# A change to a kernel

A Trainium2 kernel in raw Bass. Each change is traced through the code before it is run; then its result is given, and at the end why.

## The inputs

From the reference program:

~~~python
kernel_name = 'mk_recurrent_d1_jaxref_r4_6749d9'
~~~

The reference program's inputs, by name, type and shape:

~~~text
L0_attn_x: float32 [8, 512, 512]
L0_attn_Wq: float32 [512, 512]
L0_attn_bq: float32 [512]
L0_attn_Wk: float32 [512, 512]
L0_attn_bk: float32 [512]
L0_attn_Wv: float32 [512, 512]
L0_attn_bv: float32 [512]
L0_attn_Wo: float32 [512, 512]
L0_attn_bo: float32 [512]
L0_ffn_SU_ug: float32 [512]
L0_ffn_SU_dp: float32 [2048]
L0_ffn_Wscale_ug: float32 [4096]
L0_ffn_Wscale_dp: float32 [512]
L0_ffn_W_up: float32 [2048, 512]
L0_ffn_W_gate: float32 [2048, 512]
L0_ffn_W_down: float32 [512, 2048]
~~~

## The kernel

This version passes the check below. Parts that the changes do not touch are left out, as marked.

~~~python
from contextlib import ExitStack
import concourse.bass as bass
from concourse import mybir
F32 = mybir.dt.float32
F16 = mybir.dt.float16
BF16 = mybir.dt.bfloat16
I32 = mybir.dt.int32
ALU = mybir.AluOpType
ACT = mybir.ActivationFunctionType
AX_X = mybir.AxisListType.X
REDUCE_MAX = bass.bass_isa.ReduceOp.max
P = 128
CHUNKS, T, D = 8, 512, 512
F = 2048
HEAD_DIM = D // 16
KB = D // P
TB = T // P
NI = F // P
EPS = 1e-5
PAIRS = CHUNKS // 2
FP = NI // 2
QKV_GROUPS = 6
GROUPS = QKV_GROUPS + 2 * FP
PIECES = GROUPS + 2
LOADS = PIECES + 2 * KB
RING, LATER_RING = (1, 2, 3, 4, 0), (1, 2, 3, 4)
X_SCALE = 256.0
# ... lines 28 to 39 left out
HI, LO = 0, 1
B11, B21, B22, T1, T2, T3, T4 = range(7)
# ... lines 42 to 44 left out
P1, P6, P7, P4, P5, P3, P2 = range(7)
# ... lines 46 to 54 left out
C11, C22, C21, C12 = range(4)
GATE_ORDER = [(d, j) for j in (C11, C22, C21, C12) for d in range(2)]
OUT_ORDER = [(d, j) for d in range(2) for j in (C11, C22, C21, C12)]
# ... lines 58 to 63 left out
SEVEN_FROM, SEVEN = 2, 6
REST = FP - SEVEN
REST_BANKS = (6, 7)
R11, R21, R22, R12 = range(7, 11)
DOWN_SLOTS = (P1, P2, P6, P7, P5, R11, P4, P3)
DOWN_ORDER = [(d, m) for ms in ((P1, P2), (P6,), (P7,), (P5,), (R11,), (R21,), (R22,), (R12,), (P4,), (P3,))
              for d in range(2) for m in ms]
# ... lines 71 to 76 stand in the diff
FOLD_DOWN_AT, TAKE_DOWN_AT = (8, 10, 12, 13), (9, 11, 13, 14)
DOWN_HIGH_AT, DOWN_LOW_AT = 14, 15
# ... lines 79 to 86 left out
for _i in range(1, FP):
# ... lines 88 to 113 left out
ORDER = [at for g in range(PIECES) for at in group_order(g)]
def products_to(p, g, m):
    return len(ORDER) * (p - 1) + ORDER.index((g, m)) + 1
# ... lines 117 to 130 left out
ALL_LOADS = [(p, n) for p in range(1, PAIRS) for n in range(LOADS)]
def loads_into(p, n):
    to = ALL_LOADS.index((p, n)) + 1
# ... lines 134 to 148 left out
def build(nc, x, x_t, wk_t, wv_t, wq_t, wo_t, ug_t, down_t, vecs, ident_in, hada_in, signs_in, out):
# ... lines 150 to 158 stand in the diff
        def sem(name):
            return ctx_stack.enter_context(nc.semaphore(name))
        h_all = sb("h_all", [P, FP * 2048])
        raw_ug = h_all[:, :].rearrange("p (i m k n) -> p i m k n", i=FP, m=2, k=KB)
        h_late = h_all[:, 2048 * (FP - 2):].bitcast(F16)
        h = h_all[:, :].bitcast(F16).rearrange("p (i t s n) -> p i t s n", i=FP, t=4, s=2)
        ring = sb("ring", [P, 5, 4096], F16)
        xops = sb("xops", [P, 2, 2, 7, 512], F16)
        work = sb("work", [P, 15, 512])
        x_ln, t_sums = work[:, 0:8, :], work[:, 8:12, :]
        spread = work[:, 8:12, :].rearrange("p (m c) n -> p m c n", m=2)
        ctx = sb("ctx", [P, 9, 512])
# ... lines 171 to 226 left out
        bv_in = sb("bv_in", [P, KB])
        s_ugw, i_ugw = sb("s_ugw", [P, 4]), sb("i_ugw", [P, 4])
        s_ug, s_w, i_ug, i_w = s_ugw[:, 0:2], s_ugw[:, 2:4], i_ugw[:, 0:2], i_ugw[:, 2:4]
        su_out = sb("su_out", [P, 2, KB])
        su2, bound = sb("su2", [P, 1]), sb("bound", [P, NI])
        s_h, i_h = sb("s_h", [P, NI]), sb("i_h", [P, NI])
        gate_out, up_out = sb("gate_out", [P, NI]), sb("up_out", [P, NI])
        coef_down = sb("coef_down", [P, NI])
        coef_e = sb("coef_e", [P, NI])
        s_d, i_d, d_out = sb("s_d", [P, 1]), sb("i_d", [P, 1]), sb("d_out", [P, KB])
        stats = sb("stats", [P, 2 * TB, 6])
# ... lines 238 to 244 stand in the diff
        bank = [ctx_stack.enter_context(nc.psum_tensor(f"bank{i}", [P, 512], F32)) for i in range(8)]
# ... lines 246 to 249 left out
        mean_root_made, mean_root_stored, spread_loaded = sem("mean_root_made"), sem("mean_root_stored"), sem("spread_loaded")
        attn_raw_loaded = [sem(f"attn_raw_loaded{m}") for m in range(4)]
        ug_loaded = [sem(f"ug_loaded{i}") for i in range(FP)]
# ... lines 253 to 260 left out
        df_stored = sem("df_stored")
        unit_loaded = [sem(f"unit_loaded{u}") for u in range(2)]
# ... lines 263 to 287 left out
        plain_done, product_done = sem("plain_done"), sem("product_done")
# ... lines 289 to 293 left out
        unit_summed, unit_hi, unit_made = sem("unit_summed"), sem("unit_hi"), sem("unit_made")
# ... lines 295 to 297 left out
        quad_done, down_done, o_done = sem("quad_done"), sem("down_done"), sem("o_done")
# ... lines 299 to 328 left out
        def rest_weight(slot, half, e, i, s):
            at = 2048 * half + 256 * (REST * e + i - SEVEN) + 128 * s
            return ring[:, slot, at:at + 128]
        def unit_part(u, a):
# ... lines 333 to 339 stand in the diff
            return unit_sums(u)[:, o // 2, 256 * (o % 2):256 * (o % 2) + 256].rearrange("p (k n) -> p k n", k=2)
        def unit_out(u):
            return unit_part(u, 2).rearrange("p c (m s n) -> p c m s n", m=4, s=2)
        def raw_down(e):
            return ring[:, 3 + e % 2, :].bitcast(F32).rearrange("p (k n) -> p k n", k=NI)
        def free_tokens(b0, b1, dt):
            return xops[:, :, :, b0:b1, :].rearrange("p a s b n -> p (a s) (b n)").bitcast(dt)
        fly_down = free_tokens(T3, T4 + 1, F32).rearrange("p r (k n) -> p r k n", k=KB)
# ... lines 348 to 391 left out
        def wait_taken(eng, p, g, j):
            kind = kind_of(g)
# ... lines 394 to 401 left out
        def wait_free(eng, p, g, j):
# ... lines 403 to 405 left out
            if g >= GROUPS and p >= SEVEN_FROM:
                eng.wait_ge(seven_done, down_to(p, 1, P3))
# ... lines 408 to 417 left out
            kind = kind_of(g - 3)
# ... lines 419 to 427 left out
        def tile_in(eng, p, g, j):
# ... lines 429 to 431 left out
            if j == C21:
                eng.wait_ge(product_done, products_to(p, g, P4))
# ... lines 434 to 437 left out
        def _(sp):
# ... lines 439 to 460 left out
            def load_first_quad(n):
# ... lines 462 to 464 left out
                elif n >= 2:
                    sp.wait_ge(quad_done, n - 1)
                src = scr_d[QUADS[n % KB], :, :, :].rearrange("p e n -> p (e n)")
                sp.dma_start(ring[:, 3 + n % 2, :], src).then_inc(slot_loaded[3 + n % 2], 16)
            def wait_used(p, n):
                if n < GROUPS:
                    sp.wait_ge(product_done, products_to(p, n, P3))
# ... lines 472 to 474 left out
                elif p >= SEVEN_FROM:
                    sp.wait_ge(product_done, products_to(p, n - 2 * KB, P3))
                elif n < GROUPS + KB:
                    sp.wait_ge(quad_done, 2 * KB * p + n - GROUPS + 1)
                elif n < PIECES + KB:
                    sp.wait_ge(product_done, products_to(p, n - KB, P3))
                else:
                    sp.wait_ge(quad_done, 2 * KB * p + n - PIECES + 1)
            def load_seven(p, n):
                slot, m = slot_of(p, n), DOWN_SLOTS[n - GROUPS]
                if p == SEVEN_FROM:
                    for u in range(2):
                        sp.wait_ge(unit_stored[u], 16 * UNITS)
                if m == R11:
                    to = ring[:, slot, :].rearrange("p (c e n) -> p c e n", c=2, e=KB)
# ... lines 490 to 493 left out
                to = ring[:, slot, 0:512 * SEVEN].rearrange("p (d n) -> p d n", d=2)
                a = FACTORS[m][0]
                if a < A11:
                    for d in range(2):
                        sp.dma_start(to[:, d, :], scr_s[a, :, d, :]).then_inc(slot_loaded[slot], 16)
                    return
                r, half = ((0, 0), (0, 1), (1, 1))[a - A11]
                sp.dma_start(to[:, :, 0:1024], scr_d[2 * half, :, 2 * r:2 * r + 2, :]).then_inc(slot_loaded[slot], 16)
                sp.dma_start(to[:, :, 1024:256 * SEVEN], scr_d[2 * half + 1, :, 2 * r:2 * r + 2, 0:1024 - 256 * REST]) \
                    .then_inc(slot_loaded[slot], 16)
            def load(p, n):
# ... lines 505 to 508 left out
                elif slot in (3, 4):
                    sp.wait_ge(quad_done, 7 + slot - 3)
# ... lines 511 to 531 left out
                sp.dma_start(ring[:, slot, :], src).then_inc(slot_loaded[slot], 16)
            def load_x(p):
# ... lines 534 to 546 stand in the diff
                        sp.wait_ge(out_stored[t], 16 * c)
                        if c >= 2 and c % 2 == 0:
                            sp.wait_ge(product_done, products_to(c // 2, PIECES - 1, P3))
# ... lines 550 to 555 left out
                    sp.dma_start(out[c, t * P:(t + 1) * P, :], x_res[:, t, :]).then_inc(out_stored[t], 16)
            def load_pair_res(p):
                for c in range(2):
                    for t in range(TB):
                        sp.dma_start(res_of(2 * p + c, t), x_t[2 * p + c, :, t, :]).then_inc(res_loaded[c], 16)
            def store_pair(p):
                for n, (d, j) in enumerate(OUT_ORDER):
                    c, t = 2 * p + CHUNK_OF[j], d + 2 * ROW_OF[j]
                    sp.wait_ge(out_ready, 8 * p + n + 1)
                    sp.dma_start(out[c, t * P:(t + 1) * P, :], res_of(c, t)).then_inc(out_stored[t], 16)
            for c in FIRST_CHUNKS:
                for t in range(TB):
                    sp.dma_start(x_ln[:, TB * c + t, :], x[c, t * P:(t + 1) * P, :]) \
# ... lines 569 to 583 left out
            for n in range(GROUPS):
# ... lines 585 to 597 left out
                if n == GROUPS - 3:
                    sp.wait_ge(flown, FP)
# ... lines 600 to 607 left out
                         ring[:, 0, :].rearrange("p (g n) -> p g n", g=2)).then_inc(o_stored, 16)
            load_res(0)
# ... lines 610 to 615 stand in the diff
            load_first_quad(2 * KB - 1)
            for p in range(1, PAIRS):
                for n in range(LOADS):
                    load(p, n)
                    if n == (len(RING) if p < SEVEN_FROM else len(LATER_RING)) - 1:
                        if p <= SEVEN_FROM:
                            store(2 * p - 1)
# ... lines 623 to 628 stand in the diff
                    load_res(2 * p)
                    store(2 * p)
                    load_res(2 * p + 1)
                else:
                    load_pair_res(p)
            store_pair(PAIRS - 1)
            for t in range(TB):
                sp.wait_ge(out_stored[t], 16 * CHUNKS)
        @block.gpsimd
        def _(pool):
            pool.memset(minus_half[:, :], -0.5).then_inc(halves_set, 1)
            pool.wait_ge(halves_set, 1)
            def rstd_of(p):
                pool.wait_ge(var_ready, p)
                pool.tensor_tensor(rstd[:, :], var_eps[:, :], minus_half[:, :], ALU.pow).then_inc(rstd_ready, 1)
            def all_max(a, b):
                return pool.partition_all_reduce(amax_all[:, a:b], amax[:, a:b], P, REDUCE_MAX)
            def load_stats(p, c):
                if c:
                    pool.wait_ge(stats_taken, 2 * p - 1)
                elif p == 1:
                    pool.wait_ge(piece_made, GROUPS)
                    for s in range(4):
                        pool.wait_ge(stage_stored[s], 16 * FP)
# ... lines 653 to 658 left out
                pool.partition_all_reduce(ctx_max_all[:, :], ctx_max[:, 8:9], P, REDUCE_MAX) \
                    .then_inc(ctx_max_all_ready, 1)
# ... lines 661 to 678 stand in the diff
                to = scr_s[:, :, d, 512 * q:512 * q + 512].rearrange("o p n -> p o n")
                for a in range(2):
                    pool.dma_start(to[:, 2 * a:2 * a + 2, :],
                                   unit_part(u, 2)[:, a, :].rearrange("p (o n) -> p o n", o=2)).then_inc(unit_stored[u % 2], 16)
            def load_blocks(n):
                if n == S_RING:
                    pool.wait_ge(quad_done, 2 * KB)
# ... lines 686 to 725 left out
            for p in range(1, PAIRS):
                if 1 < p < PAIRS - 1:
                    load_stats(p + 1, 0)
                    load_stats(p + 1, 1)
                if p < PAIRS - 1:
# ... lines 731 to 742 stand in the diff
                act.wait_ge(attn_raw_loaded[m], 16)
# ... lines 744 to 747 left out
            def normalise_second(t):
                act.wait_ge(shift_made, 1)
                at = x_ln[:, TB * FIRST_CHUNKS[1] + t, :]
                act.activation(at, at, ACT.Identity, bias=shift[:, t:t + 1],
                               scale=rstd[:, TB * FIRST_CHUNKS[1] + t:TB * FIRST_CHUNKS[1] + t + 1]) \
                    .then_inc(xn_second_ready, 1)
            def first_x_high(a):
# ... lines 755 to 757 left out
                act.activation(xops[:, kk, HI, b, :], src[:, :], ACT.Copy).then_inc(x_hi, 1)
# ... lines 759 to 776 stand in the diff
                    act.wait_ge(plain_done, 4 * n - 8)
# ... lines 778 to 790 left out
            def ug_high(n, second):
                q, k0 = 2 * (n - QKV_GROUPS) + second, 0 if second else 2
                act.wait_ge(fold_done, q + 1)
                if q < 4:
                    act.wait_ge(normed, FP)
# ... lines 796 to 850 left out
            def down_high(e):
                for a in range(2):
                    act.wait_ge(d_scaled, 4 * e + 2 * a + 2)
                    if not a:
# ... lines 855 to 862 stand in the diff
                act.wait_ge(piece_stored[0], 16 * 8)
# ... lines 864 to 882 left out
            def unit_high(u):
                act.wait_ge(unit_summed, u + 1)
                if u >= 2:
# ... lines 886 to 891 stand in the diff
                wait_free(act, p, g, j)
                if g >= GROUPS:
                    take_o(p, g, j).then_inc(copied, 1)
                else:
                    act.activation(tile(g, j), chain_bank(g)[:, :], ACT.Copy).then_inc(copied, 1)
# ... lines 897 to 922 left out
            def hidden_high(p, g, j):
                i = (g - QKV_GROUPS) // 2
                act.wait_ge(h_made, 32 * p + 4 * i + j + 1)
                if p:
                    act.wait_ge(quad_done, 2 * KB * min(p, SEVEN_FROM))
# ... lines 928 to 931 left out
                if p == SEVEN_FROM:
                    for u in range(2):
                        act.wait_ge(unit_stored[u], 16 * UNITS)
# ... lines 935 to 938 left out
            def hidden_sums_high(p, i):
                g = QKV_GROUPS + 2 * i + 1
                act.wait_ge(hidden_summed, sums_of_hidden(p, i))
                act.activation(h[:, i, TILE_OF[C12], HI, :], tile(g, C12), ACT.Copy).then_inc(h_hi, 1)
# ... lines 943 to 948 left out
            def take(p, g, j):
                kind = kind_of(g)
# ... lines 951 to 958 left out
                elif kind == IS_O and j == C21:
                    act.wait_ge(product_done, products_to(p, g, P4))
# ... lines 961 to 988 left out
            def group(p, g):
# ... lines 990 to 996 left out
                if g and kind_of(g - 1) == IS_UP:
                    take(p, g - 1, C22)
                if g:
                    take(p, g - 1, C21)
                copy_sum(p, g, 2)
                if g + 1 < GROUPS:
                    copy_sum(p, g + 1, 0)
# ... lines 1004 to 1006 left out
                        load_late(late_sums(g - 1) + 1)
# ... lines 1008 to 1015 stand in the diff
                act.activation(down_tile(d, j), chain_bank(d)[:, :], ACT.Copy).then_inc(seven_copied, 1)
            def seven_gate(p, d, j):
# ... lines 1018 to 1021 left out
                else:
                    act.wait_ge(seven_summed, down_summed_to(p, d, {C11: "11", C22: "22", C12: "12"}[j]))
                    src = down_tile(d, j)
                act.activation(down_tile(d, j), src, ACT.Silu, scale=d_out[:, t:t + 1]).then_inc(gate_ready, 1)
            def seven_and_o(p):
# ... lines 1027 to 1034 left out
                if p < PAIRS - 1:
                    x_high(p + 1, 0)
                    t_high(p + 1, 0)
                    x_high(p + 1, 1)
                    t_high(p + 1, 1)
                for d, j in GATE_ORDER:
                    seven_gate(p, d, j)
# ... lines 1042 to 1053 stand in the diff
                    if t < TB - 1:
                        act.wait_ge(down_done, 3 * c + t + 1)
                    else:
                        act.wait_ge(quad_done, KB * c + KB)
# ... lines 1058 to 1061 left out
            def take_out(c):
                act.wait_ge(out_scaled, 1)
                for t in range(TB):
# ... lines 1065 to 1067 left out
                    elif t == 0:
                        for s in range(4):
                            act.wait_ge(stage_stored[s], 16 * FP)
# ... lines 1071 to 1104 left out
            for p in range(1, PAIRS):
                for g in range(GROUPS):
                    group(p, g)
                for j in (C22, C21, C12):
                    take(p, GROUPS - 1, j)
                if p >= SEVEN_FROM:
                    seven_and_o(p)
                    continue
# ... lines 1113 to 1127 stand in the diff
            class Chain:
                def __init__(self, counter):
                    self.counter, self.n = counter, 0
                def after(self, ins):
                    self.n += 1
                    ins.then_inc(self.counter, 1)
                    dve.wait_ge(self.counter, self.n)
# ... lines 1135 to 1180 left out
            def first_inverse_root():
# ... lines 1182 to 1185 left out
                for _ in range(NEWTON_STEPS):
                    prep.after(dve.scalar_tensor_tensor(newton[:, :], rstd[:, :], -0.5, rstd[:, :], ALU.mult, ALU.mult))
                    prep.after(dve.tensor_tensor(newton[:, :], newton[:, :], var_eps[:, :], ALU.mult))
                    prep.after(dve.scalar_tensor_tensor(rstd[:, :], newton[:, :], 1.5, rstd[:, :], ALU.add, ALU.mult))
            def scale_root():
                prep.after(dve.tensor_scalar(rstd[:, :], rstd[:, :], X_SCALE, None, ALU.mult))
            def second_shift():
                at = slice(TB * FIRST_CHUNKS[1], TB * FIRST_CHUNKS[1] + TB)
                dve.scalar_tensor_tensor(shift[:, :], mean_var[:, at, 0], -1.0, rstd[:, at], ALU.mult, ALU.mult) \
                    .then_inc(shift_made, 1)
            def normalise(t):
                dve.tensor_scalar(x_ln[:, t, :], x_ln[:, t, :], mean_var[:, t, 0:1], rstd[:, t:t + 1],
                                  ALU.subtract, ALU.mult).then_inc(xn_ready, 1)
# ... lines 1199 to 1208 stand in the diff
                    dve.wait_ge(x_t_loaded[c], 16 * p)
                    at = x_ln[:, KB * c:KB * c + KB, :]
                    mean, root = (spread[:, m, c, :].unsqueeze(1).to_broadcast([P, KB, T]) for m in range(2))
                    prep.after(dve.tensor_tensor(at, at, mean, ALU.subtract))
                    dve.tensor_tensor(at, at, root, ALU.mult).then_inc(x_made, 1)
            def first_x_high(a):
                kk, b = FIRST_BLOCKS[a]
                dve.wait_ge(xp_done, a + 1)
                dve.tensor_scalar(xops[:, kk, HI, b, :], bank[X_BANKS[kk, b]][:, :], 1.0, None, ALU.mult) \
                    .then_inc(x_mid_hi, 1)
            def first_x_low(a):
# ... lines 1220 to 1225 left out
                last = dve.tensor_tensor(xops[:, kk, LO, b, :], src[:, :], xops[:, kk, HI, b, :], ALU.subtract)
                if a % 4 == 1:
                    last.then_inc(x_half, 1)
# ... lines 1229 to 1235 stand in the diff
                else:
                    dve.wait_ge(x_made, 2 * p)
                prep.after(dve.tensor_tensor(t_sums[:, 0, :], b12, b11, ALU.subtract))
# ... lines 1239 to 1248 stand in the diff
                dve.wait_ge(x_hi, len(HIGH_BY_ACT) + 3 * n + 3)
                for a in range(2):
                    b = T1 + 2 * a
                    last = dve.tensor_tensor(xops[:, kk, LO, b:b + 2, :], t_sums[:, 2 * a:2 * a + 2, :],
                                             xops[:, kk, HI, b:b + 2, :], ALU.subtract)
                last.then_inc(x_ready, 1)
            def add(p, g, j):
                at, m = ((right_bank(g), P2), (left_bank(g), P5), None, (left_bank(g), P3))[j]
                dve.wait_ge(product_done, products_to(p, g, m))
                dve.wait_ge(copied, 3 * nth(p, g) + (1, 3, 0, 2)[j])
                if g >= GROUPS:
                    dve.scalar_tensor_tensor(o_tile(p, g, j), at[:, :], o_out[:, 0:1], o_tile(p, g, j),
                                             ALU.mult, ALU.add) \
                        .then_inc(summed, 1)
                else:
                    dve.tensor_tensor(tile(g, j), at[:, :], tile(g, j), ALU.add).then_inc(summed, 1)
# ... lines 1265 to 1282 left out
            def context(p, g, j):
# ... lines 1284 to 1286 left out
                elif p > SEVEN_FROM:
                    dve.wait_ge(product_done, products_to(p - 1, PIECES - 1, P3))
# ... lines 1289 to 1302 left out
            def hidden_low(p, g, j):
# ... lines 1304 to 1308 left out
                dve.tensor_tensor(at[:, LO, :], tile(g, j), at[:, HI, :], ALU.subtract).then_inc(h_ready, 1)
            def hidden_sums(p, i, part):
                g = QKV_GROUPS + 2 * i + 1
                b11, b22, b21, b12 = (tile(g, j) for j in (C11, C22, C21, C12))
# ... lines 1313 to 1316 left out
                else:
                    dve.tensor_tensor(b11, b22, b11, ALU.subtract)
                    dve.tensor_tensor(b21, b21, b22, ALU.subtract).then_inc(hidden_summed, 1)
            def hidden_sums_low(p, i):
# ... lines 1321 to 1323 left out
                dve.tensor_tensor(at[:, LO, :], tile(g, C12), at[:, HI, :], ALU.subtract).then_inc(h_ready, 1)
# ... lines 1325 to 1328 left out
            def use(p, g, j):
                kind = kind_of(g)
# ... lines 1331 to 1350 left out
            def split_ctx(p, n):
# ... lines 1352 to 1358 left out
                dve.scalar_tensor_tensor(at[:, LO, :], ctx_f(n), s_c[:, 0:1], at[:, HI, :],
                                         ALU.mult, ALU.subtract).then_inc(ctx_split, 1)
            def ctx_sums(p, kk):
                b11, b12, b21, b22 = (ctx_f(4 * kk + n) for n in range(KB))
# ... lines 1363 to 1372 left out
                dve.tensor_tensor(s4, b21, s2, ALU.subtract).then_inc(ct_made, 1)
# ... lines 1374 to 1392 left out
            def weight_scale(m):
# ... lines 1394 to 1400 left out
                dve.sem_inc(attn_scaled, 1)
            def attn_low(n):
# ... lines 1403 to 1405 left out
                dve.scalar_tensor_tensor(at[:, LO, :, :, :], attn_rows(raw_attn[m], n // 3), s_attn[:, m:m + 1],
                                         at[:, HI, :, :, :], ALU.mult, ALU.subtract).then_inc(piece_made, 1)
# ... lines 1408 to 1414 left out
            def s_sums(n):
                src = s_raw(n)
                to = s_sum(n)
                a11, a12, a21, a22 = (src[:, k:k + 2, r, :] for r in range(2) for k in (0, 2))
# ... lines 1419 to 1431 left out
                dve.tensor_tensor(to[:, S4, :, :], a12, to[:, S2, :, :], ALU.subtract).then_inc(s_summed, 1)
            def s_low(n):
                src, to = s_sum(n).rearrange("p o k n -> p (o k n)"), s_out(n)
# ... lines 1435 to 1442 left out
            def read_norms():
                dve.wait_ge(normed, FP)
# ... lines 1445 to 1462 left out
            def scale_hidden():
# ... lines 1464 to 1477 left out
                dve.sem_inc(coef_ready, 1)
# ... lines 1479 to 1499 left out
            def fold_low(i, m):
                dve.wait_ge(flown_hi, 2 * i + m + 1)
                dve.scalar_tensor_tensor(flown_low(i, m).rearrange("p (r n) -> p r n", r=2),
                                         raw_ug[:, i, m, :, :].rearrange("p (r k) n -> p r (k n)", r=2),
                                         s_w[:, m:m + 1], flown_high[:, 2 * m:2 * m + 2, :],
                                         ALU.mult, ALU.subtract).then_inc(flown_split, 1)
            def fly_down_level(e, level):
                raw, mid = raw_down(e).rearrange("p (r k) n -> p r k n", r=KB), fly_down
                src, dst = (mid, raw) if level % 2 else (raw, mid)
                if level == 0:
                    dve.wait_ge(d_squared, KB)
# ... lines 1511 to 1517 stand in the diff
                    low, high = (src[:, :, lows, :], src[:, :, highs, :])
# ... lines 1519 to 1522 left out
                dve.tensor_tensor(to_low, low, high, ALU.add)
                last = dve.tensor_tensor(to_high, low, high, ALU.subtract)
# ... lines 1525 to 1560 left out
            def o_scale():
# ... lines 1562 to 1565 left out
                dve.sem_inc(o_scaled, 1)
# ... lines 1567 to 1575 left out
            def gated(c, t):
# ... lines 1577 to 1597 left out
                dve.tensor_tensor(res_of(c, t), res_of(c, t), gate_of(c, t), ALU.add).then_inc(out_ready, 1)
            def pair_outputs(p, ns):
                for n in ns:
                    d, j = OUT_ORDER[n]
                    gated(2 * p + CHUNK_OF[j], d + 2 * ROW_OF[j])
            def seven_add(p, d, a):
                m, j, at = {"22a": (P5, C22, left_bank(d)), "11": (R11, C11, right_bank(d)),
                            "22": (R22, C22, bank[REST_BANKS[d]]), "12": (P3, C12, left_bank(d))}[a]
                dve.wait_ge(seven_done, down_to(p, d, m))
                dve.wait_ge(seven_copied, down_copied_to(p, d, {C11: P1, C12: P6, C22: P7}[j]))
                if a == "22":
# ... lines 1609 to 1616 stand in the diff
                dve.tensor_tensor(unit_sum(u, S3), a11, a21, ALU.subtract)
                prep.after(dve.tensor_tensor(unit_sum(u, S2), unit_sum(u, S1), a11, ALU.subtract))
                dve.tensor_tensor(unit_sum(u, S4), a12, unit_sum(u, S2), ALU.subtract).then_inc(unit_summed, 1)
            def unit_low(u):
                dve.wait_ge(unit_hi, u + 1)
                to = unit_out(u)
                dve.tensor_tensor(to[:, :, :, LO, :], unit_sums(u).rearrange("p c (m n) -> p c m n", m=4),
                                  to[:, :, :, HI, :], ALU.subtract).then_inc(unit_made, 1)
# ... lines 1625 to 1663 left out
            def group(p, g):
# ... lines 1665 to 1671 left out
                add(p, g, C11)
                if g >= 2 and in_seven(p, g - 2):
                    hidden_sums_low(p, (g - 2 - QKV_GROUPS) // 2)
                if g:
                    use(p, g - 1, C12)
# ... lines 1677 to 1679 left out
                add(p, g, C22)
                if g and in_seven(p, g - 1):
                    hidden_sums(p, i, 1)
# ... lines 1683 to 1695 stand in the diff
                    s_sums(late_sums(g))
                if p < PAIRS - 1:
# ... lines 1698 to 1702 left out
            def seven_and_o(p):
                if p < PAIRS - 1:
                    x_sums(p + 1, 0)
                    t_low(p + 1, 0)
# ... lines 1707 to 1716 left out
                add(p, GROUPS + 1, C11)
                add(p, GROUPS + 1, C22)
                pair_outputs(p, (2, 3))
                add(p, GROUPS + 1, C12)
            def last_sums(p):
                g = GROUPS - 1
                use(p, g, C22)
                hidden_low(p, g, C11)
                use(p, g, C21)
                hidden_low(p, g, C22)
                add(p, g, C12)
# ... lines 1728 to 1733 stand in the diff
            scale_root()
# ... lines 1735 to 1779 left out
            t_low(1, 1)
            s_low(S_EARLY + 4)
            outputs(1)
            for p in range(1, PAIRS):
# ... lines 1784 to 1787 left out
                if p < PAIRS - 1:
                    normalise_pair(p + 1)
# ... lines 1790 to 1810 stand in the diff
        def _(pe):
            def plain_tile(g, j):
                at, r, c = first_piece(g), ROW_OF[j], CHUNK_OF[j]
                terms = [(kk, dh, s, xs) for kk in range(2) for dh in range(2) for s, xs in ((HI, HI), (HI, LO), (LO, HI))]
                for n, (kk, dh, s, xs) in enumerate(terms):
                    mm = pe.matmul(plain_bank(g, j)[:, :], at[:, s, 2 * dh + kk, r, :],
                                   xops[:, kk, xs, PLAIN_B[dh][c], :],
# ... lines 1818 to 1910 left out
            def product(p, g, m):
# ... lines 1912 to 1921 left out
                to = chain_bank(g) if m in (P1, P6, P7, P4) else right_bank(g) if m == P2 else left_bank(g)
# ... lines 1923 to 1929 left out
                mm.then_inc(product_done, 1)
# ... lines 1931 to 1964 left out
            def seven(p, d, m):
# ... lines 1966 to 1980 left out
                to = chain_bank(d) if m in (P1, P6, P7, P4) else right_bank(d) if m == P2 else left_bank(d)
# ... lines 1982 to 1992 left out
            def rest(p, d, m):
# ... lines 1994 to 1996 left out
                if m == R11:
                    pe.wait_ge(slot_loaded[slot], 16 * loads_into(p, n))
                    pe.wait_ge(h_ready, 32 * p + 4 * FP)
# ... lines 2000 to 2007 left out
                to = {R11: right_bank(d), R21: chain_bank(d), R22: bank[REST_BANKS[d]], R12: left_bank(d)}[m]
# ... lines 2009 to 2078 left out
            def down_part(c, a, ts):
# ... lines 2080 to 2102 left out
                elif ts[-1] == TB - 1:
                    mm.then_inc(quad_done, 1)
# ... lines 2105 to 2107 left out
            def out_product(c, t):
                if c == 0 and t == 0:
# ... lines 2110 to 2112 left out
                    pe.wait_ge(stage_made, 4 * FP)
# ... lines 2114 to 2186 left out
~~~

## The check

Each version is built for the chip and then run in the instruction-level simulator with its race detector on. The run must end, and the outputs must be finite and agree with the reference within bounds. A version can fail by a data race, a semaphore race, a deadlock, NaN or inf, wrong values, a read of memory that it has not written, or a refusal by the build. The simulator fills memory that was never written with NaN and refuses most reads of bytes that still belong to an earlier tile.

## Change 1, to the kernel above

~~~diff
--- before.py
+++ after.py
@@ -71,6 +71,7 @@
 DOWN_COPIES = ((0, P1), (1, P1), (0, P6), (1, P6), (0, P7), (1, P7))
 DOWN_SUMS = [(d, a) for a in ("22a", "11", "22", "12") for d in range(2)]
 UNITS = SEVEN
+LATE_OUTS = {0: (4,), 1: (5,), 4: (6, 7)}
 PROBE, SQUARE_DOWN_AT = (2, 3, 0, 1), (15, 16, 19, 20)
 DOWN_FROM, DOWN_EVERY = 20, 16
 FLY_DOWN_AT, SCALE_DOWN_AT = (1, 2, 3, 4), 4
@@ -150,9 +151,9 @@
     scr_g = nc.dram_tensor("scr_g", (PIECES, P, 4096), F16, kind="Internal").ap()
     scr_f = nc.dram_tensor("scr_f", (2 * FP, P, 1024), F32, kind="Internal").ap()
     scr_d = nc.dram_tensor("scr_d", (KB, P, KB, 1024), F16, kind="Internal").ap()
-    scr_df = nc.dram_tensor("scr_df", (KB, P, 2048), F32, kind="Internal").ap()
+    scr_u = nc.dram_tensor("scr_u", (FP, P, 2, 2, 256), F32, kind="Internal").ap()
     scr_s = nc.dram_tensor("scr_s", (4, P, 2, 256 * SEVEN), F16, kind="Internal").ap()
-    scr_m = nc.dram_tensor("scr_m", (2, 2 * TB, P), F32, kind="Internal").ap()
+    scr_m = nc.dram_tensor("scr_m", (4 * TB, P), F32, kind="Internal").ap()
     with ExitStack() as ctx_stack:
         def sb(name, shape, dt=F32):
             return ctx_stack.enter_context(nc.sbuf_tensor(name, shape, dt))
@@ -238,7 +239,7 @@
         mean_var = sb("mean_var", [P, 2 * TB, 2])
         var_eps, rstd = sb("var_eps", [P, 2 * TB]), sb("rstd", [P, 2 * TB])
         newton, shift = sb("newton", [P, 2 * TB]), sb("shift", [P, TB])
-        mean_root = sb("mean_root", [P, 2, 2 * TB])
+        mean_root, mean_root_t = sb("mean_root", [P, 32]), sb("mean_root_t", [P, 32])
         ctx_max, ctx_max_all = sb("ctx_max", [P, 9]), sb("ctx_max_all", [P, 1])
         s_c, i_c = sb("s_c", [P, 1]), sb("i_c", [P, 1])
         o_in, o_out = sb("o_in", [P, 1]), sb("o_out", [P, 1])
@@ -333,7 +334,7 @@
             i0, at = ((0, 2), (2, 2), (4, 2), (6, 2), (4, 0), (6, 0))[3 * (u % 2) + a]
             return h[:, i0:i0 + 2, at, :, :].rearrange("p c s n -> p c (s n)")
         def unit_raw(u):
-            return unit_part(u, 0).bitcast(F32).rearrange("p c (k r n) -> p c k r n", k=2, r=2)
+            return unit_part(u, 0).bitcast(F32).rearrange("p r (h k n) -> p r h k n", h=2, k=2)
         def unit_sums(u):
             return unit_part(u, 1).bitcast(F32)
         def unit_sum(u, o):
@@ -534,13 +535,15 @@
                 sp.wait_ge(h_ready, 32 * p)
                 for c in range(2):
                     sp.dma_start(x_ln[:, KB * c:KB * c + KB, :], x_t[2 * p + c, :, :, :]).then_inc(x_t_loaded[c], 16)
+            def store_stats(p):
+                sp.wait_ge(mean_root_made, p)
+                for b in range(KB):
+                    sp.dma_start(scr_m[:, 32 * b:32 * b + 32], mean_root_t[32 * b:32 * b + 4 * TB, :]) \
+                        .then_inc(mean_root_stored, 16)
             def spread_stats(p):
-                sp.wait_ge(mean_root_made, p)
-                sp.dma_start(scr_m.rearrange("m t p -> p m t"), mean_root[:, :, :], allow_slow_non_contiguous=True) \
-                    .then_inc(mean_root_stored, 16)
-                sp.wait_ge(mean_root_stored, 16 * p)
+                sp.wait_ge(mean_root_stored, 64 * p)
                 sp.dma_start(spread.rearrange("p m c n -> p (m c n)"),
-                             scr_m.rearrange("m t p -> (m t p)").partition_broadcast(P)).then_inc(spread_loaded, 16)
+                             scr_m.rearrange("t p -> (t p)").partition_broadcast(P)).then_inc(spread_loaded, 16)
             def load_res(c):
                 for t in range(TB):
                     if c:
@@ -610,6 +613,8 @@
             for n in range(KB, 2 * KB - 1):
                 load_first_quad(n)
                 if n == KB:
+                    store_stats(1)
+                elif n == KB + 1:
                     spread_stats(1)
             store(0)
             load_res(1)
@@ -623,6 +628,7 @@
                         else:
                             store_pair(p - 1)
                     if n == GROUPS + (4 if p < SEVEN_FROM else 3) and p < PAIRS - 1:
+                        store_stats(p + 1)
                         load_x(p + 1)
                         spread_stats(p + 1)
                 if p < SEVEN_FROM:
@@ -661,18 +667,6 @@
             def down_bound(n):
                 pool.wait_ge(d_squared, n + 1)
                 all_max(M_DOWN + n, M_DOWN + n + 1).then_inc(d_bounded, 1)
-            def load_unit(u):
-                d, q = u % 2, u // 2
-                if u < 2:
-                    pool.wait_ge(quad_done, 3 * KB)
-                    pool.wait_ge(df_stored, 16 * KB)
-                else:
-                    pool.wait_ge(unit_summed, u - 1)
-                for r in range(2):
-                    src = scr_df[d + 2 * r, :, :].rearrange("p (c k n) -> p c k n", c=2, k=FP)
-                    for half in range(2):
-                        pool.dma_start(unit_raw(u)[:, half, :, r, :], src[:, half, 2 * q:2 * q + 2, :]) \
-                            .then_inc(unit_loaded[u % 2], 16)
             def store_unit(u):
                 d, q = u % 2, u // 2
                 pool.wait_ge(unit_made, u + 1)
@@ -731,12 +725,8 @@
                     rstd_of(p + 1)
                 ctx_max_of(p)
                 if p == SEVEN_FROM - 1:
-                    load_unit(0)
-                    load_unit(1)
                     for u in range(UNITS):
                         store_unit(u)
-                        if u + 2 < UNITS:
-                            load_unit(u + 2)
         @block.scalar
         def _(act):
             def square_attn(m):
@@ -759,18 +749,16 @@
             def x_high(p, kk):
                 act.wait_ge(x_made, 2 * p)
                 if not kk:
-                    if p > SEVEN_FROM:
-                        act.wait_ge(product_done, products_to(p - 1, GROUPS - 1, P3))
-                    else:
-                        act.wait_ge(product_done, len(ORDER) * (p - 1))
                     if p == 1:
                         act.wait_ge(plain_done, 4 * GROUPS)
+                    else:
+                        act.wait_ge(product_done, products_to(p - 1, GROUPS - 1, P3))
                 act.activation(xops[:, kk, HI, B11:B21 + 1, :], x_ln[:, kk:kk + 3:2, :], ACT.Copy).then_inc(x_hi, 1)
                 act.activation(xops[:, kk, HI, B22, :], x_ln[:, KB + 2 + kk, :], ACT.Copy).then_inc(x_hi, 1)
             def t_high(p, kk):
                 act.wait_ge(t_made, 2 * p + kk - 1)
                 if p == 1:
-                    act.wait_ge(df_stored, 16 * KB)
+                    act.wait_ge(df_stored, 64 * KB)
                 act.activation(xops[:, kk, HI, T1:T4 + 1, :], t_sums, ACT.Copy).then_inc(x_hi, 1)
             def wait_half_slot(n):
                 if n >= 3:
@@ -855,8 +843,10 @@
                         act.wait_ge(d_folded, 4 * e + 4)
                     act.activation(made_down(e)[:, 8 * a:8 * a + 8, HI, :].rearrange("p (r k) n -> p r k n", r=2),
                                    fly_down[:, 2 * a:2 * a + 2, :, :], ACT.Copy).then_inc(d_hi, 1)
-                act.dma_start(scr_df[e, :, :].rearrange("p (r k n) -> p r k n", r=KB, k=KB), fly_down) \
-                    .then_inc(df_stored, 16)
+                for j in range(KB):
+                    half, q0 = j // 2, 2 * (j % 2)
+                    to = scr_u[2 * q0 + e % 2:2 * q0 + 4:2, :, e // 2, half, :].rearrange("q p n -> p q n")
+                    act.dma_start(to, fly_down[:, j, :, :].rearrange("p (q k) n -> p q (k n)", q=2)).then_inc(df_stored, 16)
             def o_high():
                 act.wait_ge(o_scaled, 1)
                 act.wait_ge(plain_done, 4 * GROUPS)
@@ -886,6 +876,14 @@
                     act.wait_ge(unit_stored[u % 2], 32 * (u // 2))
                 act.activation(unit_out(u)[:, :, :, HI, :], unit_sums(u).rearrange("p c (m n) -> p c m n", m=4),
                                ACT.Copy).then_inc(unit_hi, 1)
+            def load_unit(u):
+                if u < 2:
+                    act.wait_ge(quad_done, 3 * KB)
+                    act.wait_ge(df_stored, 64 * KB)
+                else:
+                    act.wait_ge(unit_summed, u - 1)
+                act.dma_start(unit_part(u, 0).bitcast(F32), scr_u[u, :, :, :, :].rearrange("p r h n -> p r (h n)")) \
+                    .then_inc(unit_loaded[u % 2], 16)
             def copy_sum(p, g, n):
                 j = (C11, C12, C22)[n]
                 act.wait_ge(product_done, products_to(p, g, (P1, P6, P7)[n]))
@@ -1008,8 +1006,6 @@
                 if g:
                     take(p, g - 1, C12)
                 take(p, g, C11)
-                if p == SEVEN_FROM and g < UNITS - 4:
-                    unit_high(4 + g)
             def seven_copy(p, d, m):
                 act.wait_ge(seven_done, down_to(p, 1, P1) if m == P1 else down_to(p, d, m))
                 j = {P1: C11, P6: C12, P7: C22}[m]
@@ -1042,12 +1038,23 @@
                 o_groups(p)
             def o_groups(p):
                 g = GROUPS
-                for n in range(3):
-                    copy_sum(p, g, n)
+                copy_sum(p, g, 0)
+                if p < SEVEN_FROM:
+                    x_high(p + 1, 0)
+                copy_sum(p, g, 1)
+                copy_sum(p, g, 2)
                 copy_sum(p, g + 1, 0)
                 take(p, g, C21)
+                if p < SEVEN_FROM:
+                    t_high(p + 1, 0)
                 copy_sum(p, g + 1, 1)
+                if p < SEVEN_FROM:
+                    unit_high(0)
+                    load_unit(2)
                 copy_sum(p, g + 1, 2)
+                if p < SEVEN_FROM:
+                    unit_high(1)
+                    load_unit(3)
                 take(p, g + 1, C21)
             def silu_outs(c):
                 for t in range(TB):
@@ -1113,15 +1120,17 @@
                 ctx_high(p, 0)
                 ctx_high(p, 1)
                 silu_outs(2 * p)
+                load_unit(0)
+                load_unit(1)
                 o_groups(p)
-                x_high(p + 1, 0)
-                t_high(p + 1, 0)
-                unit_high(0)
                 x_high(p + 1, 1)
-                unit_high(1)
+                unit_high(2)
+                load_unit(4)
                 t_high(p + 1, 1)
-                unit_high(2)
                 unit_high(3)
+                load_unit(5)
+                unit_high(4)
+                unit_high(5)
                 silu_outs(2 * p + 1)
         @block.vector
         def _(dve):
@@ -1199,10 +1208,10 @@
             def means_and_roots(p):
                 dve.wait_ge(rstd_ready, p)
                 if p > 1:
-                    dve.wait_ge(mean_root_stored, 16 * (p - 1))
-                dve.tensor_scalar(mean_root[:, 0, :], mean_var[:, :, 0], 1.0, None, ALU.mult)
-                prep.after(dve.tensor_scalar(mean_root[:, 1, :], rstd[:, :], X_SCALE, None, ALU.mult))
-                dve.sem_inc(mean_root_made, 1)
+                    dve.wait_ge(mean_root_stored, 64 * (p - 1))
+                dve.tensor_scalar(mean_root[:, 0:2 * TB], mean_var[:, :, 0], 1.0, None, ALU.mult)
+                prep.after(dve.tensor_scalar(mean_root[:, 2 * TB:4 * TB], rstd[:, :], X_SCALE, None, ALU.mult))
+                dve.transpose(mean_root_t[:, :], mean_root[:, :]).then_inc(mean_root_made, 1)
             def normalise_pair(p):
                 dve.wait_ge(spread_loaded, 16 * p)
                 for c in range(2):
@@ -1229,7 +1238,9 @@
                 elif a % 4 == 3:
                     last.then_inc(x_ready, 1)
             def x_sums(p, kk):
-                n = 2 * p + kk - 2
+                x_adds(p, kk)
+                x_low(p, kk)
+            def x_adds(p, kk):
                 b11, b21, b12, b22 = (x_ln[:, k, :] for k in (kk, 2 + kk, KB + kk, KB + 2 + kk))
                 if kk:
                     dve.wait_ge(x_ready, 2 * p + 1)
@@ -1239,10 +1250,12 @@
                 dve.tensor_tensor(t_sums[:, 2, :], b22, b12, ALU.subtract)
                 prep.after(dve.tensor_tensor(t_sums[:, 1, :], b22, t_sums[:, 0, :], ALU.subtract))
                 dve.tensor_tensor(t_sums[:, 3, :], b21, t_sums[:, 1, :], ALU.subtract).then_inc(t_made, 1)
+            def x_low(p, kk):
+                n = 2 * p + kk - 2
                 dve.wait_ge(x_hi, len(HIGH_BY_ACT) + 3 * n + 2)
                 dve.tensor_tensor(xops[:, kk, LO, B11:B21 + 1, :], x_ln[:, kk:kk + 3:2, :],
                                   xops[:, kk, HI, B11:B21 + 1, :], ALU.subtract)
-                dve.tensor_tensor(xops[:, kk, LO, B22, :], b22, xops[:, kk, HI, B22, :], ALU.subtract)
+                dve.tensor_tensor(xops[:, kk, LO, B22, :], x_ln[:, KB + 2 + kk, :], xops[:, kk, HI, B22, :], ALU.subtract)
             def t_low(p, kk):
                 n = 2 * p + kk - 2
                 dve.wait_ge(t_made, n + 1)
@@ -1511,7 +1524,7 @@
                     dve.wait_ge(d_loaded[e], 16 if e < 2 else 32)
                     if e:
                         dve.wait_ge(d_made, e)
-                        dve.wait_ge(df_stored, 16 * e)
+                        dve.wait_ge(df_stored, 64 * e)
                 lows = (slice(0, KB, 2), slice(0, 2))[level % 2]
                 highs = (slice(1, KB, 2), slice(2, KB))[level % 2]
                 if level < 2:
@@ -1609,8 +1622,8 @@
                     dve.wait_ge(seven_summed, down_summed_to(p, d, "22a"))
                 dve.tensor_tensor(down_tile(d, j), at[:, :], down_tile(d, j), ALU.add).then_inc(seven_summed, 1)
             def unit_add(u):
-                a11, a12, a21, a22 = (unit_raw(u)[:, half, :, r, :] for r in range(2) for half in range(2))
-                dve.wait_ge(unit_loaded[u % 2], 64 * (u // 2 + 1))
+                a11, a12, a21, a22 = (unit_raw(u)[:, r, half, :, :] for r in range(2) for half in range(2))
+                dve.wait_ge(unit_loaded[u % 2], 16 * (u // 2 + 1))
                 if u >= 2:
                     dve.wait_ge(unit_made, u - 1)
                 prep.after(dve.tensor_tensor(unit_sum(u, S1), a21, a22, ALU.add))
@@ -1683,13 +1696,8 @@
                 if g:
                     hidden_low(p, g - 1, C12)
                 use(p, g, C11)
-                if p > SEVEN_FROM and g < 2:
-                    pair_outputs(p - 1, (4 + 2 * g, 5 + 2 * g))
-                if p == SEVEN_FROM and g < UNITS - 4:
-                    unit_add(4 + g)
-                    unit_low(3 + g)
-                    if g == UNITS - 5:
-                        unit_low(4 + g)
+                if p > SEVEN_FROM and g in LATE_OUTS:
+                    pair_outputs(p - 1, LATE_OUTS[g])
                 if p == 1 and late_sums(g - 1) is not None:
                     s_low(late_sums(g - 1))
                 if p == 1 and late_sums(g) is not None:
@@ -1728,6 +1736,7 @@
                 use(p, g, C12)
                 hidden_low(p, g, C21)
                 hidden_low(p, g, C12)
+            dve.memset(mean_root[:, :], 0.0)
             dve.memset(ones[:, :], 1.0).then_inc(ones_set, 1)
             first_stats()
             first_inverse_root()
@@ -1790,21 +1799,31 @@
                 if p >= SEVEN_FROM:
                     seven_and_o(p)
                     continue
-                for g in (GROUPS, GROUPS + 1):
-                    for j in (C11, C22, C12):
-                        add(p, g, j)
+                g = GROUPS
+                add(p, g, C11)
+                x_adds(p + 1, 0)
+                add(p, g, C22)
+                x_low(p + 1, 0)
+                unit_add(0)
+                add(p, g, C12)
+                add(p, g + 1, C11)
+                unit_add(1)
+                add(p, g + 1, C22)
+                unit_low(0)
+                add(p, g + 1, C12)
+                t_low(p + 1, 0)
                 outputs(2 * p)
-                x_sums(p + 1, 0)
-                t_low(p + 1, 0)
-                unit_add(0)
-                x_sums(p + 1, 1)
-                unit_add(1)
-                unit_low(0)
-                t_low(p + 1, 1)
                 unit_add(2)
                 unit_low(1)
+                x_sums(p + 1, 1)
                 unit_add(3)
                 unit_low(2)
+                t_low(p + 1, 1)
+                unit_add(4)
+                unit_low(3)
+                unit_add(5)
+                unit_low(4)
+                unit_low(5)
                 outputs(2 * p + 1)
             pair_outputs(PAIRS - 1, range(4, 8))
         @block.tensor
~~~

### Trace

1. Diff in order.
 - `LATE_OUTS = {0: (4,), 1: (5,), 4: (6, 7)}` is a new constant.
 - `scr_df` becomes `scr_u` (8, P, 2, 2, 256); `scr_m` becomes (16, P).
 - `mean_root` becomes [P, 32], and `mean_root_t` is new.
 - `unit_raw` has its axes reordered.
 - SP gets `store_stats` (4 DMAs, `mean_root_stored` 64 per pair), split off from `spread_stats`.
 - `load_unit` moves from Pool to ACT, one DMA, `unit_loaded` 16.
 - `x_high` waits on group 21 for p=2; `df_stored` counts 64 per e.
 - ACT `o_groups` and DVE's pair-1 tail interleave x work and all six units.
 - `means_and_roots` transposes; `x_sums` is split in two.
 - DVE `group` emits late outputs by `LATE_OUTS`; the unit work leaves pair 2's groups. A memset of `mean_root` is added.

2. Statistics. The vector transpose works in 32x32 blocks, so `mean_root_t[32b+t, n] = mean_root[32b+n, t]`. The store of rows `32*b:32*b+16` into `scr_m[:, 32b:32b+32]` gives `scr_m[t, p]`. With t = 8m + 4c + t', the flat order matches `p (m c n)`. Columns 16 to 31 come from the memset, and DVE's many `prep.after` waits on later instructions stand between it and the transpose. The transpose follows `prep.after` on the second half. Rewriting both tiles at p waits for `64 * (p - 1)`, the total of all earlier stores. Bytes and counts agree.

3. First-pair SP order. `store_stats(1)` sits at n=4 and `spread_stats(1)` at n=5, both inside `range(4, 7)`. The spread now also follows the wait `quad_done >= 4`, which is chunk 0's own down work. No printed line makes that work need pair 1's spread.

4. `scr_u` addressing. Take e=3, j=1: half=0, q0=2, so the slice is `5:8:2`, u = 5 and 7, third index 1. The source row j holds blocks 4 to 7, split as q=2, k=2. The old reader took for u=5 (d=1, q=2) `scr_df[1+2r]`, half 0, k 4:6, which is the same pair of blocks. e=0, j=0 gives u = 0 and 2, and e=3, j=3 gives u = 5 and 7, half 1. The load's destination is [P, 2, 512] fp32 and its source `p r (h n)` is [P, 2, 512]; `unit_raw` reads r, h, k, n. Four e times four DMAs times 16 is 256 = `64 * KB`, and DVE's `64 * e` is a full total each time. Addresses hold.

5. Could `load_unit(0)` on ACT block before `o_groups(1)`? It waits `quad_done` 12. `silu_outs(2)` just before it waits `KB * c + KB` = 12 on the last t, so nothing new is waited for. Each parity has one load in flight: `load_unit(u)` waits `unit_summed` u-1, which follows `unit_add(u-2)`, and that waited for the previous load. `16 * (u // 2 + 1)` is exact.

6. Pair-1 tail, ACT against DVE.
 - DVE `add(1,22,C11)` needs copy 0; `x_adds(2,0)` needs `x_made` 4, given by `normalise_pair(2)`, and raises `t_made` to 3.
 - DVE `add(22,C22)` needs copy 2, behind ACT `x_high(2,0)`, which needs only `x_made` 4 and group 21's products.
 - `unit_add(0)` and `unit_add(1)` need loads already issued.
 - DVE `add(23,C22)` needs ACT past `t_high(2,0)` (`t_made` 3), `unit_high(0)` and `load_unit(2)` (`unit_summed` 1). All are earlier on DVE.
 - `unit_low(0)` needs `unit_hi` 1, placed before that copy.
 - Middle: `unit_add(2)` needs `unit_made` 1; `unit_high(2)` needs `unit_summed` 3 and `unit_stored[0]` 32, from Pool's `store_unit(0)`.
 - Last: `unit_high(5)` needs `unit_summed` 6; DVE reaches `unit_add(5)` after `unit_low(3)`, which needs `unit_hi` 4, and ACT gives it before `load_unit(5)`.
 `x_hi` order stays 2, 1, 2, 1. This interleaving runs through.

7. Does `x_high(2,0)` overwrite operands of the o products? It writes `xops` with pair 1's o products outstanding. The placement of the context operands is left out. For later pairs the o products already run after `x_high(p+1, 0)`. Also `load_res` waits for `PIECES - 1` before writing `x_res`, which hints that the operands lie there. No printed line shows a conflict.

8. `LATE_OUTS` at p=3. DVE `group(3, g)` now raises `out_ready` for pair 2's output 4 at g=0, 5 at g=1, and 6 and 7 only at g=4. The consumer is SP's `store_pair(2)`, whose loop waits `out_ready` `8 * p + n + 1`, so 17 up to 24. Where does SP stand then? In `for n in range(LOADS)`: `load(p, n)`, then at `n == len(LATER_RING) - 1` = 3 the `else` branch runs `store_pair(p - 1)`. So SP issues loads 0, 1, 2, 3 of pair 3 and then must see `out_ready` 24 before `load(3, 4)`.

9. What does DVE need to reach g=4's outputs? In `group(3,4)` the block stands after `add(p, g, C11)`, `add(p, g, C22)` and `use(p, g, C11)`. `add(3,4,C11)` waits `product_done` at `products_to(3, 4, P2)`. Load n serves group n: `wait_used` for `n < GROUPS` waits `products_to(p, n, P3)`. Group 4's weights are therefore load 4, which SP has not issued. PE's own wait in `product` is left out, but `product_done` cannot legitimately reach group 4 without that piece.

10. Does another increment supply 23 and 24? `out_ready` grows by one per `gated`: chunks 0 to 3 give 16, `seven_and_o(2)` emits pair 2's early outputs up to index 3, giving 20, g=0 gives 21, g=1 gives 22. Then SP waits for 23, DVE waits for group 4's products, PE waits for piece 4, and piece 4 waits behind SP. Before the change, 23 and 24 came at g=1, whose piece was among the four loaded, so no cycle stood there.

11. Weighing. Statistics, `scr_u` and the unit interleaving hold on the printed lines; the only open spot is the unseen operand placement of step 7. The cycle SP → DVE → PE → SP in pair 3 depends on no timing and occurs on every schedule. The forecast is that the run stops in pair 3 with SP stuck in `store_pair(2)` at `out_ready` 23.

Verdict before the run: it deadlocks (chance of passing: 5 in 100).

### Result

The version deadlocked.

~~~text
DeadlockException: Deadlock detected!
simulate(): machine quiescent with 7 timeline(s) still parked — deadlock:
  Core 0: SP waits for DVE, DVE waits for ACT, ACT waits for PE, PE waits for SP.
  Core 0: SP is stuck at I-522 (DMACopy, kernel.py:568): out_ready (Sem252) is 22 and must be >= 23. DVE I-6400 (TensorTensor, kernel.py:1611) would add 1, but comes 21 instructions after I-6365, where DVE is stuck; 9 more instructions would add to it.
  Core 0: DVE is stuck at I-6365 (TensorScalarPtr, kernel.py:1281): act_tiles (Sem226) is 151 and must be >= 152. ACT I-3032 (Activation, kernel.py:911) would add 1, but comes 4 instructions after I-3027, where ACT is stuck; 40 more instructions would add to it.
  Core 0: ACT is stuck at I-3027 (EventSemaphore, just before kernel.py:894): product_done (Sem223) is 361 and must be >= 362. PE I-12479 (Matmult, kernel.py:1946) would add 1, but comes 6 instructions after I-12473, where PE is stuck; 142 more instructions would add to it.
  Core 0: PE is stuck at I-12473 (EventSemaphore, just before kernel.py:1946): slot_loaded1 (Sem139) is 288 and must be >= 304. SP I-526 (DMACopy, kernel.py:533) would add 16, but comes 2 instructions after I-522, where SP is stuck; 8 more instructions would add to it.
  Core 0: PL is stuck at I-811 (PartitionAllReduce, kernel.py:665): ctx_max_ready (Sem231) is 3 and must be >= 4. DVE I-6835 (TensorReduce, kernel.py:1360) would add 1, but comes 285 instructions after I-6365, where DVE is stuck.
~~~

## Trying a fix

Steps 8 to 10 found this cycle: SP holds `out_ready` 22 and needs 23, PE needs `slot_loaded1` 304, and ACT needs `product_done` 362. Outputs 6 and 7 must precede group 3, whose ACT takes follow `copy_sum(p, g + 1, 0)`; group 1 is their former place.

~~~diff
--- before.py
+++ after.py
@@ -72,5 +72,5 @@
 DOWN_SUMS = [(d, a) for a in ("22a", "11", "22", "12") for d in range(2)]
 UNITS = SEVEN
-LATE_OUTS = {0: (4,), 1: (5,), 4: (6, 7)}
+LATE_OUTS = {0: (4,), 1: (5, 6, 7)}
 PROBE, SQUARE_DOWN_AT = (2, 3, 0, 1), (15, 16, 19, 20)
 DOWN_FROM, DOWN_EVERY = 20, 16
~~~

Group 1's block needs only pieces 0 to 2, all issued before `store_pair(2)`, so `out_ready` reaches 24 and SP goes on to load 4. The count stays eight per pair, and outputs 6 and 7 are read no later than in the passing kernel. Output 5 keeps its changed place, which the failed run already passed. What remains is a fault later in pair 3 that the stop hid, or wrong values, which only the finished run compares. Chance of passing: 90 in 100.

The patched version passed the check.

The run confirms that the cycle is gone and no second fault lay behind it; the patched version was not run on a chip. The patch cures the fault, and gives up the move of outputs 6 and 7 to g=4. "must precede group 3" holds only while SP runs `store_pair` ahead of load 4; storing 6 and 7 after later loads would also serve. "whose ACT takes follow" fits `take(p, g - 1, C12)` and `take(p, g, C11)`; those of C22 and C21 come earlier.

## Why change 1 failed

The deciding rule comes from the code and the message: a queue issues nothing behind an unmet wait, and these waits close a cycle. What protected these lines before was that the last increments came in a trip whose own piece, and the next one that `copy_sum(p, g + 1, 0)` asks for, were already issued. No timing enters, so a chip would hang too; the Trainium skill's page "Debugging Trainium Hangs" lists an unsatisfiable set of semaphore waits as a cause of hangs.

The trace in hindsight. The forecast was right, by the right cause. Steps 8 to 10 decided it. Step 10 is false in one link: "DVE waits for group 4's products". DVE is parked on `act_tiles`, still in group 3, and it is ACT that waits for `product_done`, so the cycle passes through ACT. Step 11 repeats the omission when it writes the cycle as SP → DVE → PE → SP. Step 9 rested on PE's left-out wait; the message shows it as `slot_loaded1`. Step 7's doubt about the placement of the o operands rested on left-out lines; the patched version keeps the order that it questions, and its pass settles the doubt for the simulator only. The statistics, `scr_u` and unit steps (2 to 6) agree with the pass.

To carry over. When a producer's increments move to a later loop trip, find the queue that waits for them and check that everything that trip needs, such as the weight load of that group and of the next one that it already starts, is issued ahead of that wait or from a queue that does not stand behind it.
